# A change to a kernel

A Trainium2 kernel in raw Bass. Each change is traced through the code before it is run; then its result is given, and at the end why.

## The inputs

From the reference program:

~~~python
kernel_name = 'mk_xattn_seq_d2_seqx_r4_ddf4c1'
~~~

The reference program's inputs, by name, type and shape:

~~~text
x: float32 [4, 512, 256]
ctx_768: float32 [4, 1601, 192]
L0_xattn_Wq1: float32 [256, 1024]
L0_xattn_Wk1: float32 [256, 1024]
L0_xattn_Wv1: float32 [256, 1024]
L0_xattn_Wo1: float32 [1024, 256]
L0_xattn_bo1: float32 [256]
L0_xattn_Wq2: float32 [256, 1024]
L0_xattn_Wk2: float32 [192, 1024]
L0_xattn_Wv2: float32 [192, 1024]
L0_xattn_Wo2: float32 [1024, 256]
L0_xattn_bo2: float32 [256]
L0_xattn_Wp: float32 [256, 2048]
L0_xattn_bp: float32 [2048]
L0_xattn_Wf: float32 [1024, 256]
L0_xattn_bf: float32 [256]
L0_xattn_g1: float32 [256]
L0_xattn_b1: float32 [256]
L0_xattn_g2: float32 [256]
L0_xattn_b2: float32 [256]
L0_xattn_g3: float32 [256]
L0_xattn_b3: float32 [256]
L1_xattn_sq_w: float32 [256, 256]
L1_xattn_sk_w: float32 [256, 256]
L1_xattn_sv_w: float32 [256, 256]
L1_xattn_so_w: float32 [256, 256]
L1_xattn_so_b: float32 [256]
L1_xattn_cq_w: float32 [256, 256]
L1_xattn_ck_w: float32 [192, 256]
L1_xattn_cv_w: float32 [192, 256]
L1_xattn_co_w: float32 [256, 256]
L1_xattn_co_b: float32 [256]
L1_xattn_n1_g: float32 [256]
L1_xattn_n1_b: float32 [256]
L1_xattn_n2_g: float32 [256]
L1_xattn_n2_b: float32 [256]
L1_xattn_n3_g: float32 [256]
L1_xattn_n3_b: float32 [256]
L1_xattn_n4_g: float32 [256]
L1_xattn_n4_b: float32 [256]
L1_xattn_f1_w1: float32 [256, 1024]
L1_xattn_f1_b1: float32 [1024]
L1_xattn_f1_w2: float32 [1024, 256]
L1_xattn_f1_b2: float32 [256]
L1_xattn_f2_w1: float32 [256, 1024]
L1_xattn_f2_b1: float32 [1024]
L1_xattn_f2_w2: float32 [1024, 256]
L1_xattn_f2_b2: float32 [256]
~~~

## The kernel

This version passes the check below. Parts that the changes do not touch are left out, as marked.

~~~python
from contextlib import ExitStack
import concourse.bass as bass
from concourse import mybir
F32 = mybir.dt.float32
F32R = mybir.dt.float32r
ALU = mybir.AluOpType
ACT = mybir.ActivationFunctionType
AX = mybir.AxisListType
P = 128
B = 4
NQ = 512
DIM = 256
KT = DIM // P
# ... lines 14 to 62 left out
class Program:
    def __init__(self, nc, ins, out, keep):
# ... lines 65 to 79 left out
        self.mean_ones = self.sbuf("mean_ones", [P, P], F32)
# ... lines 81 to 84 left out
    def sem(self, name):
        handle = self.phase_sems.enter_context(self.nc.semaphore(name))
        self.handles.append(handle)
        return handle
# ... lines 89 to 95 left out
    def vcol(self, name, t):
        at = VEC_AT[name] + t
        return self.vec[:, at:at + 1]
def setup_phase(pr):
# ... lines 100 to 102 left out
    with ExitStack() as st:
# ... lines 104 to 109 left out
        def _(pool):
            nc.gpsimd.memset(pr.ones[:], 1.0)
            nc.gpsimd.memset(pr.mean_ones[:], 1.0 / DIM)
# ... lines 113 to 120 left out
def project_phase(pr, name, after=None, ff=None, attn=None, x_in=None, x_out=None):
# ... lines 122 to 132 left out
    AHEAD = {("mean", 0), ("var", 0), ("scale", 0), ("shift", 0), ("after", 0), ("after", 1), ("residual", 0)}
    prologue = [("after", 0), ("after", 1), ("residual", 0)] * bool(after)
    prologue += [("mean", 0), ("var", 0), ("scale", 0), ("shift", 0)]
# ... lines 136 to 141 left out
    if ff and attn and cross:
        order = (gates[:1] + [("context", 0)] + gates[1:] + [("after", 0)] + outs + [("mean", 1), ("swap_x", 0)]
                 + ks[:2] + [("var", 1), ("after", 1)] + ks[2:4] + [("scale", 1)] + ks[4:6] + [("shift", 1)]
                 + ks[6:] + [("residual", 0)] + qs + [("mean", 0)] + vs[:3] + [("var", 0)] + vs[3:6]
                 + [("scale", 0)] + vs[6:8] + [("shift", 0)] + vs[8:])
    elif ff and attn:
        order = (gates + [("after", 0)] + outs + [("mean", 1), ("swap_x", 0), ("var", 1), ("after", 1),
                                 ("scale", 1), ("shift", 1), ("residual", 0)] + qs[:1] + [("mean", 0)] + qs[1:]
                 + ks[:1] + [("var", 0)] + ks[1:] + vs[:2] + [("scale", 0), ("shift", 0)] + vs[2:])
    elif attn and cross:
        order = ([("swap_x", 0)] + qs[:4] + [("context", 0)] + qs[4:] + [("after", 0), ("after", 1),
                 ("residual", 0)] + kvs[:2] + [("mean", 0)] + kvs[2:5] + [("var", 0)] + kvs[5:8] + [("scale", 0)]
                 + kvs[8:10] + [("shift", 0)] + kvs[10:])
    elif attn:
        order = ([("swap_x", 0)] + qs[:4] + [("mean", 0)] + qs[4:6] + [("var", 0)] + qs[6:] + kvs[:5]
                 + [("scale", 0)] + kvs[5:] + [("shift", 0)])
    else:
        order = gates + [("after", 0)] + outs + [("swap_x", 0), ("after", 1), ("residual", 0), ("mean", 0),
                                                 ("var", 0), ("scale", 0), ("shift", 0)]
    last_order = [s for s in order if s not in AHEAD]
    def d_tiles(kind):
        return {"mean": 1, "var": 1, "q": 1, "k": 1, "out": 1, "gate": int(geglu)}.get(kind, 0)
# ... lines 164 to 166 left out
    ND, NA = sum(d_tiles(k) for k, _ in order), sum(a_tiles(k) for k, _ in order)
    GR = 2 if geglu else 3
    NAB = 2 if after else 4
# ... lines 170 to 175 left out
    def ln_no(ln, b):
# ... lines 177 to 179 left out
    def sem(what):
        return pr.sem(f"{name}_{what}")
# ... lines 182 to 185 left out
    d_tile, d_read, a_tile, a_read = sem("d_tile"), sem("d_read"), sem("a_tile"), sem("a_read")
# ... lines 187 to 189 left out
    squared, inverted, rooted, scaled = sem("squared"), sem("inverted"), sem("rooted"), sem("scaled")
# ... lines 191 to 195 left out
    with ExitStack() as st:
# ... lines 197 to 215 left out
        xc, sq = sb("xc", [P, KT, NQ]), sb("sq", [P, KT, NQ])
        ud = sq if ff and attn else sb("ud", [P, KT, NQ])
        var, dev = sb("var", [P, NQ]), sb("dev", [P, NQ])
# ... lines 219 to 232 left out
        ps = st.enter_context(nc.psum_tensor(f"{name}_ps", [P, 8, BANK], F32))
        pieces, split_by = [], {}
        for which, hi, lo, p, t, n in weights:
            src = pr.ins[which].rearrange("(t p) n -> p t n", p=p)
            for_context = cross and which in attn[4:6]
            step = 1 if for_context else max(1, 1024 // n)
            for t0 in range(0, t, step):
                for n0 in range(0, n, 1024):
# ... lines 241 to 243 left out
                    pieces.append((src[:, t0:t1, n0:n1], hi[:, t0:t1, n0:n1], lo[:, t0:t1, n0:n1],
                                   p, t1 - t0, n1 - n0, stacked))
            split_by[which] = len(pieces)
        rooms = [t[:, 0:2].rearrange("p k n -> p (k n)")
                 for t in [xc, sq] + ([] if ff and attn else [ud]) + ([gate] if ff else [])
# ... lines 249 to 279 left out
        def _(sp):
# ... lines 281 to 292 left out
            def store_split(b, step, d, scr, m, c0, w):
                n = split_no[step]
                sp.wait_ge(d_read, 1 + d_count(b, d) + 1)
                for part, src in zip(scr, (sp_hi, sp_lo)):
                    sp.dma_start(rows_of(part, b, m, c0, w), words(src[:, n % SPL, 0:w]))\
                        .then_inc(split_stored[n % SPL], 16)
            def element(b, steps, more):
# ... lines 300 to 303 left out
                for kind, m in steps:
                    if kind == "swap_x":
                        if x_out is not None:
                            sp.wait_ge(d_read, 1 + d_count(b, d))
                            sp.dma_start(x_out[bass.ds(b, 1)].rearrange("b p t n -> (b p) t n"), x[:])\
                                .then_inc(x_stored, 16)
                        elif more:
                            sp.wait_ge(d_read, 1 + d_count(b, d))
# ... lines 312 to 367 left out
        def _(pe):
            def element(b, steps):
                nxt = 0 if b is None else b + 1
                d = ac = 0
                def d_bank():
                    if b is not None:
                        pe.wait_ge(d_read, 1 + d_count(b, max(d - 3, 0)))
# ... lines 375 to 378 left out
                def statistic(src):
                    out = d_bank()
                    for kt in range(KT):
                        last = nc.tensor.matmul(out, pr.mean_ones[:], src[:, kt, :],
                                                start=(kt == 0), stop=(kt == KT - 1))
                    last.then_inc(d_tile, 1)
                for kind, m in steps:
# ... lines 386 to 394 left out
                    elif kind == "mean":
                        if m:
                            pe.wait_ge(d_read, 1 + d_count(b, d))
# ... lines 398 to 401 left out
                        statistic(x)
                    elif kind == "var":
                        pe.wait_ge(squared, 2 * ln_no(m, of) + 2)
                        statistic(sq)
                    elif kind == "gate":
                        if m == 0:
                            pe.wait_ge(w_split, split_by[ff[5]])
                            pe.wait_ge(z_done, ln_no(0, b) + 1)
# ... lines 410 to 412 left out
                        if geglu:
                            product3(d_bank(), w1, (slice(m * P, (m + 1) * P),), z[0], (slice(None),), KT)\
                                .then_inc(d_tile, 1)
                    elif kind == "out":
                        pe.wait_ge(u_lo, 1 + (b + 1) * FT)
                        product3(d_bank(), w2, (slice(m * P, (m + 1) * P),), u, (slice(None),), FT)\
                            .then_inc(d_tile, 1)
                    elif kind in ("q", "k", "v"):
                        pe.wait_ge(w_split, len(pieces))
                        if kind == "q" or not cross:
                            pe.wait_ge(z_done, ln_no(last_ln(), b) + 1)
                            src = z[-1]
                        else:
                            pe.wait_ge(ctx_split, b + 1)
                        if kind == "q":
                            product3(d_bank(), wq, (slice(m * P, (m + 1) * P),), src, (slice(None),), KT)\
                                .then_inc(d_tile, 1)
                        elif kind == "k":
# ... lines 431 to 434 left out
                            else:
                                last = product3(out, wk, (rows,), src, (cols,), KT)
                            last.then_inc(d_tile, 1)
                        else:
                            r = a.chunk_rows(m)
                            for hf in range(vhalf):
# ... lines 441 to 444 left out
                                else:
                                    last = product3(out, src, (rows,), wv, (cols,), KT)
# ... lines 447 to 456 left out
        def _(act):
            def element(b, steps):
                nxt = 0 if b is None else b + 1
                d = ac = 0
                def u_round(m):
                    if geglu:
                        act.wait_ge(d_read, 1 + d_count(b, m + 1))
# ... lines 464 to 466 left out
                for kind, m in steps:
                    of = nxt if m == 0 else b
                    if kind == "mean":
                        for n, half in enumerate(HALVES):
                            act.wait_ge(centred, 2 * ln_no(m, of) + n + 1)
                            nc.scalar.activation(sq[:, :, half], xc[:, :, half], ACT.Square).then_inc(squared, 1)
                    elif kind == "scale":
                        for n, half in enumerate(HALVES):
                            act.wait_ge(inverted, 2 * ln_no(m, of) + n + 1)
                            nc.scalar.activation(dev[:, half], var[:, half], ACT.Sqrt).then_inc(rooted, 1)
                    elif kind == "shift":
                        act.wait_ge(d_tile, d_count(b, d))
                        if b is not None and ac:
                            act.wait_ge(a_tile, b * NA + ac)
                        for n, half in enumerate(HALVES):
                            act.wait_ge(scaled, 2 * ln_no(m, of) + n + 1)
# ... lines 483 to 486 left out
                    elif kind == "gate":
                        act.wait_ge(a_tile, b * NA + ac + 1)
                        if geglu:
                            act.wait_ge(d_read, 1 + d_count(b, max(m - 1, 0)))
# ... lines 491 to 501 left out
                    elif kind in ("q", "k"):
                        n, w = split_no[kind, m], NQ if kind == "q" else k_place(m)[2]
                        act.wait_ge(d_tile, d_count(b, d) + 1)
                        act.wait_ge(split_stored[n % SPL], 1 + 32 * (b * uses[n % SPL] + n // SPL))
                        nc.scalar.copy(sp_hi[:, n % SPL, 0:w], ps[:, d % 4, 0:w]).then_inc(hi_done, 1)
                    elif kind == "v":
# ... lines 508 to 511 left out
                        for hf in range(vhalf):
                            act.wait_ge(a_tile, b * NA + ac + hf + 1)
                            src = ps[0:r, 4 + (ac + hf) % NAB, 0:vw]
                            if a.layer == 0:
                                dst = v_sb[0:r, m % VPL, hf * vw:(hf + 1) * vw]
                            else:
                                dst = v_sb[0:r, m % VPL, :].rearrange("p (h m) -> p h m", m=32)[:, :, 0:16]
                                src = src.rearrange("p (h m) -> p h m", m=16)
                            nc.scalar.copy(dst, src).then_inc(a_read, 1)
# ... lines 521 to 532 left out
        def _(dve):
            def element(b, steps):
                nxt = 0 if b is None else b + 1
                d = 0
                def tile_here():
                    dve.wait_ge(d_tile, d_count(b, d) + 1)
# ... lines 539 to 543 left out
                for kind, m in steps:
                    of = nxt if m == 0 else b
                    if kind == "residual":
# ... lines 547 to 549 left out
                        for t in range(KT):
                            dve.wait_ge(r_tile, KT * nxt + t + 1)
                            nc.vector.scalar_tensor_tensor(out=x[:, t, :], in0=ps[:, 6 + t, :],
                                                           scalar=pr.vcol(after[2], t), in1=x_from[:, t, :],
                                                           op0=ALU.add, op1=ALU.add).then_inc(r_read, 1)
                    elif kind == "mean":
                        mean = tile_here()
                        for half in HALVES:
                            for kt in range(KT):
                                last = nc.vector.tensor_tensor(xc[:, kt, half], x[:, kt, half], mean[:, half],
                                                               ALU.subtract)
                            last.then_inc(centred, 1)
                        dve.wait_ge(centred, 2 * ln_no(m, of) + 2)
                        dve.sem_inc(d_read, 1)
                    elif kind == "var":
                        nc.vector.tensor_scalar(var[:], tile_here(), EPS, None, ALU.add).then_inc(d_read, 1)
                        dve.wait_ge(d_read, 1 + d_count(b, d) + 1)
                        for half in HALVES:
                            nc.vector.reciprocal(var[:, half], var[:, half]).then_inc(inverted, 1)
                    elif kind == "scale":
                        for n, half in enumerate(HALVES):
                            dve.wait_ge(rooted, 2 * ln_no(m, of) + n + 1)
# ... lines 572 to 577 left out
                    elif kind == "shift":
                        for n, half in enumerate(HALVES):
                            dve.wait_ge(z_hi_done, 2 * ln_no(m, of) + n + 1)
                            for kt in range(KT):
                                last = nc.vector.scalar_tensor_tensor(
                                    out=z[m][1][:, kt, half], in0=ud[:, kt, half],
                                    scalar=pr.vcol(ln_vectors[m][1], kt), in1=z[m][0][:, kt, half].bitcast(F32),
                                    op0=ALU.add, op1=ALU.subtract)
                        last.then_inc(z_done, 1)
                    elif kind == "gate":
                        if geglu:
# ... lines 589 to 591 left out
                            nc.vector.scalar_tensor_tensor(
                                out=uf[:, m % GR, :], in0=t, scalar=pr.vcol(ff[4], m), in1=gate[:, m % GR, :],
                                op0=ALU.add, op1=ALU.mult).then_inc(d_read, 1)
# ... lines 595 to 602 left out
                    elif kind == "out":
                        nc.vector.scalar_tensor_tensor(out=x[:, m, :], in0=tile_here(), scalar=pr.vcol(ff[6], m),
                                                       in1=x[:, m, :], op0=ALU.add, op1=ALU.add)\
                            .then_inc(d_read, 1)
                    elif kind in ("q", "k"):
# ... lines 608 to 610 left out
                        nc.vector.tensor_tensor(sp_lo[:, n % SPL, 0:w], t[:, 0:w],
                                                sp_hi[:, n % SPL, 0:w].bitcast(F32), ALU.subtract)\
                            .then_inc(d_read, 1)
                    d += d_tiles(kind)
            dve.sem_inc(d_read, 1)
# ... lines 616 to 629 left out
def feed_phase(pr, name, after, ff, attn=None, x_in=None, x_out=None):
# ... lines 631 to 651 left out
    def of(b, steps):
        return [(kind, m, b) for kind, m in steps] if 0 <= b < B else []
# ... lines 654 to 657 left out
    def window_plain(b):
        return (gates(b + 1, 0, 3) + front(b + 2) + gates(b + 1, 3, 4) + norm(0, b + 2, "mean")
                + gates(b + 1, 4, 6) + norm(0, b + 2, "var") + gates(b + 1, 6, FT) + of(b + 1, outs[:1])
                + norm(0, b + 2, "scale") + of(b + 1, outs[1:2]) + norm(0, b + 2, "shift") + of(b + 1, outs[2:]))
    def window_self(b):
        held = of(b - 1, qs + ks) if b == LAST else []
        held_v = of(b - 1, vs) if b == LAST else []
        now = b if b != LAST - 1 else B
        return (gates(b + 1, 0, 1) + norm(1, b, "mean") + gates(b + 1, 1, 4) + held + norm(1, b, "var")
                + gates(b + 1, 4, 5) + norm(1, b, "scale") + front(b + 2) + held_v + gates(b + 1, 5, 7)
                + norm(1, b, "shift") + gates(b + 1, 7, FT) + of(b + 1, outs[:1]) + norm(0, b + 2, "mean") + of(now, qs + ks)
                + norm(0, b + 2, "var") + of(now, vs) + norm(0, b + 2, "scale") + of(b + 1, outs[1:2])
                + norm(0, b + 2, "shift") + of(b + 1, outs[2:]))
    def window_cross(b):
        held, now = (b, B) if b == LAST else (B, b if b else B)
        return (gates(b + 1, 0, 1) + norm(1, b, "mean") + of(b if b else B, [("context", 0)]) + gates(b + 1, 1, 2)
                + of(b if b else B, [("context", 1)]) + gates(b + 1, 2, 4) + of(held, kvs[:9]) + norm(1, b, "var")
                + of(held, kvs[9:15]) + gates(b + 1, 4, 6) + norm(1, b, "scale") + of(held, kvs[15:])
                + front(b + 2) + gates(b + 1, 6, FT) + of(b + 1, outs[:1]) + norm(1, b, "shift")
                + norm(0, b + 2, "mean") + of(now, kvs[:13]) + norm(0, b + 2, "var")
                + of(now, kvs[13:]) + of(now + 1, [("load_context", 0)]) + of(b, qs) + norm(0, b + 2, "scale")
                + of(b + 1, outs[1:2]) + norm(0, b + 2, "shift") + of(b + 1, outs[2:]))
    def takes_d(kind):
        return kind in ("after", "mean", "var", "q", "k", "out") or (kind == "gate" and geglu)
    def takes_a(kind):
        return kind in ("gate", "v")
    ND, NA = 4, 4
    GR = 2 if geglu else 3
    SPL = 4 if cross else 3
    VPL = 8 if cross else 4
    NR = 8
    OP = 2
    def sem(what):
        return pr.sem(f"{name}_{what}")
    w_hi, w_split = sem("w_hi"), sem("w_split")
    x_loaded, o_loaded, x_stored = sem("x_loaded"), sem("o_loaded"), sem("x_stored")
    o_first = [sem(f"o_first{n}") for n in range(ko // OP)]
    w_raw = [sem(f"w_raw{s}") for s in range(NR)]
    ctx_loaded, ctx_hi_done, ctx_split = sem("ctx_loaded"), sem("ctx_hi_done"), sem("ctx_split")
# ... lines 697 to 702 stand in the diff
    split_stored = [sem(f"split_stored{s}") for s in range(SPL)]
    v_stored = [sem(f"v_stored{s}") for s in range(VPL)]
    pad_done = sem("pad_done")
    with ExitStack() as st:
        def sb(what, shape, dt=F32):
            return st.enter_context(nc.sbuf_tensor(f"{name}_{what}", shape, dt))
        weights = []
        def weight(which, p, t, n):
            pair = [sb(f"{which}_{h}", [p, t, n], F32R) for h in ("hi", "lo")]
            weights.append((which, pair[0], pair[1], p, t, n))
            return pair
        wo = weight(after[1], P, ko, DIM)
        if cross:
            wk = weight(attn[4], P, KT, a.inner)
            wv = weight(attn[5], P, KT, a.inner)
        w1 = weight(ff[3], P, KT, FF * (1 + geglu))
        w2 = weight(ff[5], P, FT, DIM)
        if attn:
            wq = weight(attn[3], P, KT, a.inner)
            if not cross:
                wk = weight(attn[4], P, KT, a.inner)
                wv = weight(attn[5], P, KT, a.inner)
        x = [sb(f"x{n}", [P, KT, NQ]) for n in range(2)]
        x_from = sb("x_from", [P, KT, NQ])
        xc, sq = sb("xc", [P, KT, NQ]), sb("sq", [P, KT, NQ])
        ud = sq
        var = sb("var", [P, NQ])
        z = [[sb(f"z{ln}_{h}", [P, KT, NQ], F32R) for h in ("hi", "lo")] for ln in range(1 + bool(attn))]
        ln_vectors = [x_[1:3] for x_ in (ff, attn) if x_]
        o = [sb(f"o_{h}", [P, ko, NQ], F32R) for h in ("hi", "lo")]
        with nc.sbuf_tensor(f"{name}_w_raw", [P, NR, 1024], F32) as raw_rooms:
            pass
# ... lines 735 to 744 left out
        ps = st.enter_context(nc.psum_tensor(f"{name}_ps", [P, ND + NA, BANK], F32))
        pieces, split_by = [], {}
        for which, hi, lo, p, t, n in weights:
            src = pr.ins[which].rearrange("(t p) n -> p t n", p=p)
            for_context = cross and which in attn[4:6]
            step = 1 if for_context else max(1, 1024 // n)
            for t0 in range(0, t, step):
                for n0 in range(0, n, 1024):
                    t1, n1 = min(t, t0 + step), min(n, n0 + 1024)
                    stacked = for_context and t0 == 1
                    pieces.append((src[:, t0:t1, n0:n1], hi[:, t0:t1, n0:n1], lo[:, t0:t1, n0:n1],
                                   p, t1 - t0, n1 - n0, stacked))
            split_by[which] = len(pieces)
        def raw_piece(i):
            p, t, n = pieces[i][3:6]
            return raw_rooms[0:p, i % NR, 0:t * n].rearrange("p (t n) -> p t n", t=t)
        def split(first, last):
            return [("piece", i, 0) for i in range(split_by[first] if first else 0, split_by[last])]
        w_o, w_1, w_last = after[1], ff[3], weights[-1][0]
        steps = split(None, w_o) + front(0)
        if cross:
            steps += split(w_o, attn[5]) + norm(0, 0, "mean") + of(0, [("context", 0), ("context", 1)])
            steps += norm(0, 0, "var") + of(0, kvs[:6]) + split(attn[5], w_last) + norm(0, 0, "scale")
            steps += of(0, kvs[6:12]) + norm(0, 0, "shift") + of(0, kvs[12:]) + of(1, [("load_context", 0)])
            steps += front(1) + gates(0, 0, 2) + norm(0, 1, "mean") + gates(0, 2, 5) + norm(0, 1, "var")
            steps += gates(0, 5, FT) + of(0, outs[:1]) + norm(0, 1, "scale") + of(0, outs[1:2])
            steps += norm(0, 1, "shift") + of(0, outs[2:])
            for b in range(B):
                steps += window_cross(b)
        elif attn:
            steps += norm(0, 0, "mean") + split(w_o, w_1) + norm(0, 0, "var") + split(w_1, w_last)
            steps += norm(0, 0, "scale") + norm(0, 0, "shift") + gates(0, 0, 4) + front(1) + gates(0, 4, 5)
            steps += norm(0, 1, "mean") + gates(0, 5, 7) + norm(0, 1, "var") + gates(0, 7, FT) + of(0, outs[:1])
            steps += norm(0, 1, "scale") + of(0, outs[1:2]) + norm(0, 1, "shift") + of(0, outs[2:])
            for b in range(B):
                steps += window_self(b)
        else:
            steps += norm(0, 0, "mean") + norm(0, 0, "var") + split(w_o, w_last) + norm(0, 0, "scale")
            steps += norm(0, 0, "shift") + gates(0, 0, 3) + front(1) + gates(0, 3, 4) + norm(0, 1, "mean")
            steps += gates(0, 4, 6) + norm(0, 1, "var") + gates(0, 6, FT) + of(0, outs[:1]) + norm(0, 1, "scale")
# ... lines 785 to 790 stand in the diff
        v_no = {step: n for n, step in enumerate(s for s in steps if s[0] == "v")}
        ln_no = {step[1:]: n for n, step in enumerate(s for s in steps if s[0] == "mean")}
        ctx_last = {b: max(d_no[s] for s in steps if s[0] == "k" and s[2] == b) for b in range(B)} if cross else {}
        v_last = {b: max(a_no[s] for s in steps if s[0] == "v" and s[2] == b) for b in range(B)} if attn else {}
        def d_bank(step):
            return ps[:, d_no[step] % ND, :]
        def a_bank(step):
            return ps[:, ND + a_no[step] % NA, :]
        def gate_no(b, m):
            return b * FT + m
        block = st.enter_context(nc.Block())
        def product3(out, w, wsl, y, ysl, kts):
            n = 0
            for kt in range(kts):
                for wi, yi in ((0, 0), (0, 1), (1, 0)):
                    last = nc.tensor.matmul(out, w[wi][(slice(None), kt) + wsl], y[yi][(slice(None), kt) + ysl],
                                            start=(n == 0), stop=(n == 3 * kts - 1))
                    n += 1
            return last
        def product5(out, x_, xsl, y, ysl):
            pairs = [(x_[0][:, 0], y[0][:, 0]), (x_[0][:, 0], y[1][:, 0]), (x_[1][:, 0], y[0][:, 0]),
                     (x_[0][:, 1], y[0][:, 1])]
            rest = (x_[0], y[1]) if x_ is not c else (x_[1], y[0])
            pairs.append(tuple(t[:, 1] for t in rest))
            for n, (p_, r_) in enumerate(pairs):
                last = nc.tensor.matmul(out, p_[:, xsl], r_[:, ysl], start=(n == 0), stop=(n == 4))
            return last
        @block.sync
        def _(sp):
            def load_x(b):
                sp.dma_start(x_from[:], x_in[b]).then_inc(x_loaded, 16)
            def load_o(b):
                for h in range(2):
# ... lines 824 to 827 left out
            def store_split(step, scr, m, c0, w):
                n, b = split_no[step], step[2]
                sp.wait_ge(d_read, d_no[step] + 1)
                for part, src in zip(scr, (sp_hi, sp_lo)):
                    flat = part.rearrange("(b g) r s -> b (g r) s", b=B)
                    sp.dma_start(flat[b, m * P:(m + 1) * P, c0:c0 + w], words(src[:, n % SPL, 0:w]))\
# ... lines 834 to 849 left out
            for step in steps:
                kind, m, b = step
                if kind == "after" and m == 1 and b < LAST:
                    sp.wait_ge(d_tile, d_no[step] + 1)
                    load_o(b + 1)
                elif kind == "residual" and b < LAST:
                    sp.wait_ge(x_summed, KT * (b + 1))
                    load_x(b + 1)
                elif kind == "load_context":
                    sp.wait_ge(d_tile, ctx_last[b - 1] + 1)
                    sp.wait_ge(a_tile, v_last[b - 1] + 1)
                    load_context(b)
                elif kind == "store_x":
                    for t in ([slice(0, KT)] if b < LAST else [slice(t, t + 1) for t in range(KT)]):
                        sp.wait_ge(d_read, d_no["out", t.stop - 1, b] + 1)
                        sp.dma_start(x_out[b][:, t], x[b % 2][:, t]).then_inc(x_stored, 16)
                elif kind == "q":
                    store_split(step, pr.q[a.name], m, 0, NQ)
                elif kind == "k":
                    store_split(step, pr.k[a.name], *k_place(m))
                elif kind == "v":
                    sp.wait_ge(a_read, a_no[step] + 1)
                    r, n = a.chunk_rows(m), v_no[step]
                    dst = pr.v[a.name][b * a.groups_b:(b + 1) * a.groups_b, 0:r, m, :]
                    sp.dma_start(dst.rearrange("g p m -> p g m"),
                                 v_sb[0:r, n % VPL, :].rearrange("p (g m) -> p g m", m=P))\
                        .then_inc(v_stored[n % VPL], 16)
            sp.wait_ge(x_stored, 16 * (B - 1 + KT))
            if attn:
                for s in range(SPL):
                    sp.wait_ge(split_stored[s], 32 * len(range(s, len(split_no), SPL)))
                for s in range(VPL):
                    sp.wait_ge(v_stored[s], 16 * len(range(s, len(v_no), VPL)))
        @block.gpsimd
        def _(pool):
            pr.clear_old(pool)
            if attn:
                pad = v_sb[:].rearrange("p s (h m) -> p (s h) m", m=32)
                nc.gpsimd.memset(pad[:, :, 16:32], 0.0).then_inc(pad_done, 1)
                pool.wait_ge(pad_done, 1)
                nc.gpsimd.memset(pad[:, :, 16:17], 1.0).then_inc(pad_done, 1)
        @block.tensor
        def _(pe):
            def free_d(step):
                if d_no[step] >= ND:
                    pe.wait_ge(d_read, d_no[step] - ND + 1)
                return d_bank(step)
            def free_a(step):
# ... lines 898 to 907 stand in the diff
                    if m:
                        continue
                    pe.wait_ge(w_split, split_by[w_o])
                    for kt in range(ko):
                        if kt % OP == 0:
                            pe.wait_ge(o_first[kt // OP], 32)
                        for t in range(KT):
                            for wi, yi in ((0, 0), (0, 1), (1, 0)):
                                last = nc.tensor.matmul(d_bank(("after", t, b)), wo[wi][:, kt, t * P:(t + 1) * P],
                                                        o[yi][:, kt], start=(kt + wi + yi == 0),
                                                        stop=(kt == ko - 1 and wi == 1))
                            if kt == ko - 1:
                                last.then_inc(d_tile, 1)
                elif kind == "after":
                    if m == 0:
# ... lines 923 to 936 stand in the diff
                        pe.wait_ge(z_done, ln_no[0, b] + 1)
                    g0 = FF * geglu + m * P
                    product3(free_a(step), w1, (slice(g0, g0 + P),), z[0], (slice(None),), KT).then_inc(a_tile, 1)
                    if geglu:
                        product3(free_d(step), w1, (slice(m * P, (m + 1) * P),), z[0], (slice(None),), KT)\
                            .then_inc(d_tile, 1)
                elif kind == "out":
                    if m == 0:
                        pe.wait_ge(w_split, split_by[ff[5]])
                    out = free_d(step)
                    for kt in range(FT):
                        if m == 0:
                            pe.wait_ge(u_lo, b * FT + kt + 1)
                        for wi, yi in ((0, 0), (0, 1), (1, 0)):
                            last = nc.tensor.matmul(out, w2[wi][:, kt, m * P:(m + 1) * P], u[yi][:, kt],
                                                    start=(kt + wi + yi == 0), stop=(kt == FT - 1 and wi == 1))
                    last.then_inc(d_tile, 1)
                elif kind in ("q", "k", "v"):
                    pe.wait_ge(w_split, split_by[attn["qkv".index(kind) + 3]])
                    if kind == "q" or not cross:
                        pe.wait_ge(z_done, ln_no[1, b] + 1)
                    else:
                        pe.wait_ge(ctx_split, KT * (b + 1))
                    if kind == "q":
                        product3(free_d(step), wq, (slice(m * P, (m + 1) * P),), z[1], (slice(None),), KT)\
                            .then_inc(d_tile, 1)
                    elif kind == "k":
                        t, c0, w = k_place(m)
                        rows, cols, out = slice(t * P, (t + 1) * P), slice(c0, c0 + w), free_d(step)[:, 0:w]
                        if cross:
                            last = product5(out, wk, rows, c, cols)
                        else:
                            last = product3(out, wk, (rows,), z[1], (cols,), KT)
                        last.then_inc(d_tile, 1)
# ... lines 971 to 979 left out
        def _(act):
            def u_round(b, m):
                if m == 0 and b == 0:
                    act.wait_ge(w_split, len(pieces))
                if geglu:
                    act.wait_ge(d_read, d_no["gate", m, b] + 1)
# ... lines 986 to 988 left out
            for step in steps:
# ... lines 990 to 993 left out
                elif kind == "mean":
                    for n, half in enumerate(HALVES):
                        act.wait_ge(centred, 2 * ln_no[m, b] + n + 1)
                        nc.scalar.activation(sq[:, :, half], xc[:, :, half], ACT.Square).then_inc(squared, 1)
                elif kind == "scale":
                    for n, half in enumerate(HALVES):
                        act.wait_ge(inverted, 2 * ln_no[m, b] + n + 1)
                        nc.scalar.activation(var[:, half], var[:, half], ACT.Sqrt).then_inc(rooted, 1)
                elif kind == "shift":
                    if m == 0 and b:
                        act.wait_ge(a_tile, a_no["gate", FT - 1, b - 1] + 1)
                        if geglu:
                            act.wait_ge(d_tile, d_no["gate", FT - 1, b - 1] + 1)
                    elif m and b and cross:
                        act.wait_ge(d_tile, d_no["q", qt - 1, b - 1] + 1)
                    elif m and b:
                        act.wait_ge(d_tile, d_no["k", len(ks) - 1, b - 1] + 1)
                        act.wait_ge(a_tile, v_last[b - 1] + 1)
                    for n, half in enumerate(HALVES):
                        act.wait_ge(scaled, 2 * ln_no[m, b] + n + 1)
# ... lines 1014 to 1017 left out
                elif kind == "gate":
                    g = gate_no(b, m)
                    act.wait_ge(a_tile, a_no[step] + 1)
                    if g >= GR and geglu:
                        act.wait_ge(d_read, d_no["gate", (g - GR) % FT, (g - GR) // FT] + 1)
# ... lines 1023 to 1033 left out
                elif kind in ("q", "k"):
                    n, w = split_no[step], NQ if kind == "q" else k_place(m)[2]
                    act.wait_ge(d_tile, d_no[step] + 1)
# ... lines 1037 to 1039 left out
                elif kind == "v":
# ... lines 1041 to 1043 left out
                        act.wait_ge(v_stored[n % VPL], 16 * (n // VPL))
                    act.wait_ge(a_tile, a_no[step] + 1)
                    dst = v_sb[0:r, n % VPL, :].rearrange("p (h m) -> p h m", m=32)[:, :, 0:16]
                    src = a_bank(step)[0:r, 0:vw].rearrange("p (h m) -> p h m", m=16)
                    nc.scalar.copy(dst, src).then_inc(a_read, 1)
        @block.vector
        def _(dve):
            def u_low(b, m):
                dve.wait_ge(u_hi, gate_no(b, m) + 1)
                nc.vector.tensor_tensor(u[1][:, m, :], uf[:, gate_no(b, m) % GR, :], u[0][:, m, :].bitcast(F32),
                                        ALU.subtract).then_inc(u_lo, 1)
            for step in steps:
                kind, m, b = step
                xb = x[b % 2]
                if step in d_no and kind != "after":
                    dve.wait_ge(d_tile, d_no[step] + 1)
                if kind == "piece":
                    dve.wait_ge(w_hi, m + 1)
                    hi, lo, stacked = pieces[m][1], pieces[m][2], pieces[m][6]
                    if stacked:
                        nc.vector.tensor_tensor(hi[CREST:P], raw_piece(m)[CREST:P], hi[CREST:P].bitcast(F32),
                                                ALU.subtract).then_inc(w_split, 1)
                    else:
                        nc.vector.tensor_tensor(lo, raw_piece(m), hi.bitcast(F32), ALU.subtract).then_inc(w_split, 1)
                elif kind == "residual":
                    dve.wait_ge(x_loaded, 16 * (b + 1))
                    if b >= 2:
                        dve.wait_ge(x_stored, 16 * (b - 1))
                    for t in range(KT):
                        dve.wait_ge(d_tile, d_no["after", t, b] + 1)
                        nc.vector.scalar_tensor_tensor(out=xb[:, t, :], in0=d_bank(("after", t, b)),
                                                       scalar=pr.vcol(after[2], t), in1=x_from[:, t, :],
# ... lines 1076 to 1081 stand in the diff
                        for kt in range(KT):
                            last = nc.vector.tensor_tensor(xc[:, kt, half], xb[:, kt, half], mean[:, half],
                                                           ALU.subtract)
                        last.then_inc(centred, 1)
                    dve.wait_ge(centred, 2 * ln_no[m, b] + 2)
                    dve.sem_inc(d_read, 1)
                elif kind == "var":
                    nc.vector.tensor_scalar(var[:], d_bank(step), EPS, None, ALU.add).then_inc(d_read, 1)
                    dve.wait_ge(d_read, d_no[step] + 1)
                    for half in HALVES:
                        nc.vector.reciprocal(var[:, half], var[:, half]).then_inc(inverted, 1)
                elif kind == "scale":
                    for n, half in enumerate(HALVES):
                        dve.wait_ge(rooted, 2 * ln_no[m, b] + n + 1)
                        for kt in range(KT):
                            last = nc.vector.scalar_tensor_tensor(
                                out=ud[:, kt, half], in0=xc[:, kt, half], scalar=pr.vcol(ln_vectors[m][0], kt),
                                in1=var[:, half], op0=ALU.mult, op1=ALU.mult)
                        last.then_inc(scaled, 1)
                elif kind == "shift":
                    for n, half in enumerate(HALVES):
                        dve.wait_ge(z_hi_done, 2 * ln_no[m, b] + n + 1)
                        for kt in range(KT):
                            last = nc.vector.scalar_tensor_tensor(
                                out=z[m][1][:, kt, half], in0=ud[:, kt, half], scalar=pr.vcol(ln_vectors[m][1], kt),
                                in1=z[m][0][:, kt, half].bitcast(F32), op0=ALU.add, op1=ALU.subtract)
                    last.then_inc(z_done, 1)
                elif kind == "gate":
                    g = gate_no(b, m)
                    if geglu:
                        dve.wait_ge(a_read, a_no[step] + 1)
                        if g >= GR:
                            dve.wait_ge(u_lo, g - GR + 1)
                        nc.vector.scalar_tensor_tensor(
                            out=uf[:, g % GR, :], in0=d_bank(step), scalar=pr.vcol(ff[4], m), in1=gate[:, g % GR, :],
                            op0=ALU.add, op1=ALU.mult).then_inc(d_read, 1)
                    if m:
                        u_low(b, m - 1)
                elif kind == "gate_end":
                    u_low(b, FT - 1)
                elif kind == "context":
                    dve.wait_ge(ctx_hi_done, KT * b + m + 1)
                    nc.vector.tensor_tensor(c[1][:, m], ctx_raw[:, m], c[0][:, m].bitcast(F32), ALU.subtract)\
                        .then_inc(ctx_split, 1)
# ... lines 1126 to 1131 stand in the diff
                    nc.vector.tensor_tensor(sp_lo[:, n % SPL, 0:w], d_bank(step)[:, 0:w],
                                            sp_hi[:, n % SPL, 0:w].bitcast(F32), ALU.subtract).then_inc(d_read, 1)
def attend_narrow(pr, name, a):
    nc = pr.nc
    pr.start_phase()
    NC, KP, S, NB, NG = a.NC, a.kp, a.keys, a.NB, a.NG
    SLOTS = 3 if a.cross else 4
    RC = 4
    PAIRS = 2 * 4 * NB
    NI = 2 * PAIRS
    E = 4 * NC
    BANKS = 7
    LEAD = 4 if a.cross else 5
    OS = 3
    T = NG * NC
    HALF = NQ // 2
    LAST = a.chunk_rows(NC - 1)
    NV = 1 + (LAST < P)
    TURN_AT, INVERT_AT = NC + 2, NC + 4 if a.cross else NC + 3
    HIGH_AT = NC + 10 if a.cross else NC + 6
    def pairs_by(tau):
        return min(NG * PAIRS, -(-PAIRS * (NC + LEAD + tau + 1) // NC))
    def cut(tau):
        return (pairs_by(tau - 1) + pairs_by(tau) + 1) // 2
    def unit_of(p):
        return next(tau for tau in range(-1, T) if p < pairs_by(tau))
    def score_place(e):
        tau, j = e // 4, e % 4 // 2
        return e + 2 * (cut(tau) if j else pairs_by(tau - 1))
    unit_at = [unit_of(p) for p in range(NG * PAIRS)]
    def item_place(g):
        tau = unit_at[g // 2]
# ... lines 1164 to 1168 left out
    def sem(what):
        return pr.sem(f"{name}_{what}")
# ... lines 1171 to 1182 left out
    with ExitStack() as st:
# ... lines 1184 to 1206 left out
        def _(sp):
# ... lines 1208 to 1256 left out
            def store(n):
# ... lines 1258 to 1261 left out
                for dst, src in zip(pr.o[a.name], (o_hi, o_lo)):
                    sp.dma_start(dst[n], words(src[:, n % OS, :])).then_inc(o_stored[n % OS], 16)
            def at(step, n):
# ... lines 1265 to 1273 left out
            for i in range(NG + 3):
                if a.cross:
                    at(load_kq, i + SLOTS - 1)
                    at(load_sums, i - 1)
                    at(load_v, i + SLOTS - 1)
                    at(store_inverses, i - 1)
                    at(load_inverses, i - 1)
                    at(store_maxima, i + 1)
                    at(load_maxima, i + 1)
                    at(store, i - 1)
                else:
                    at(load_maxima, i + 1)
                    at(load_kq, i + SLOTS - 1)
                    at(load_v, i + SLOTS - 1)
                    at(store_maxima, i + 2)
                    at(store, i - 3)
# ... lines 1290 to 1314 left out
        def _(pe):
# ... lines 1316 to 1319 left out
            def maxima(p0, p1):
                for g in range(2 * p0, 2 * p1):
# ... lines 1322 to 1328 left out
                    rows, at = slice(64 * r, 64 * r + 63), a.block_at[nb]
                    nc.tensor.matmul(ring[:, n % BANKS, 0:a.blk], qst[i % SLOTS][rows, j, t * P:(t + 1) * P],
                                     kst[i % SLOTS][rows, j, at:at + a.blk], start=True, stop=True)\
# ... lines 1332 to 1476 left out
def attend_wide(pr, name, a):
# ... lines 1478 to 1516 left out
    def sem(what):
        return pr.sem(f"{name}_{what}")
# ... lines 1519 to 1529 left out
    with ExitStack() as st:
# ... lines 1531 to 1556 left out
        def _(sp):
# ... lines 1558 to 1569 left out
            def load_second(n):
                s, k_hi, q_lo = n % SLOTS, pr.k[a.name][0][n], pr.q[a.name][1][n]
                for dst, src in ((k2[s], k_hi), (q2[s], q_lo)):
                    sp.dma_start(words(dst[0:64]), src.rearrange("(h r) s -> r h s", h=2)).then_inc(loaded2[s], 16)
# ... lines 1574 to 1590 left out
            def store(n):
                sp.wait_ge(o_lo_done, n + 1)
                for dst, src in zip(pr.o[a.name], (o_hi, o_lo)):
                    sp.dma_start(dst[n], words(src[:, n % OS, :])).then_inc(o_stored[n % OS], 16)
            def at(step, n):
# ... lines 1596 to 1609 left out
            for i in range(NG + 3):
                if a.cross:
                    at(load_kq, i + SLOTS - 1)
                    at(load_second, i + SLOTS - 1)
                    at(load_v, i + SLOTS - 1)
                    at(store_maxima, i + 1)
                    at(load_maxima, i + 1)
                    at(store, i - 1)
                else:
                    at(load_kq, i + SLOTS - 1)
                    at(load_second, i + SLOTS - 1)
                    at(load_v, i + SLOTS - 1)
                    at(store, i - 3)
# ... lines 1623 to 1625 left out
        def _(pool):
# ... lines 1627 to 1632 left out
            def add(i, m):
# ... lines 1634 to 1642 left out
                nc.gpsimd.tensor_tensor(prob_sum[:, h], prob_of(i * NCP + cp, h), other, ALU.add)\
                    .then_inc(pool_sum, 1)
            def merge(i, h):
# ... lines 1646 to 1648 left out
                nc.gpsimd.tensor_tensor(chunk_sum[:, i % CS, h, :], prob_sum[:, h, 0, :], prob_sum[:, h, 1, :], ALU.add)\
                    .then_inc(merged, 1)
            for i in range(NG):
                for m in range(len(pool_sums)):
                    add(i, m)
# ... lines 1654 to 1656 left out
        def _(pe):
# ... lines 1658 to 1662 left out
            def maxima(p0, p1):
                for p in range(p0, p1):
# ... lines 1665 to 1667 left out
                    for h in range(2):
                        g = 2 * p + h
                        bank_free((True, g))
                        rows, at = slice(64 * h, 64 * h + 64), a.block_at[nb]
                        nc.tensor.matmul(ring[:, max_bank(g), 0:a.blk], qst[i % SLOTS][rows, h, t * P:(t + 1) * P],
                                         kst[i % SLOTS][rows, h, at:at + a.blk], start=True, stop=True)\
# ... lines 1674 to 1726 left out
        def _(act):
# ... lines 1728 to 1747 left out
            def prob_free(w, h):
# ... lines 1749 to 1751 left out
                if one in pool_sums:
                    act.wait_ge(pool_sum, i * len(pool_sums) + pool_sums.index(one) + 1)
# ... lines 1754 to 1778 left out
        def _(dve):
# ... lines 1780 to 1807 left out
            def last_sum(i):
# ... lines 1809 to 1812 left out
                nc.vector.tensor_tensor(prob_sum[0:rows, :, 0, :], prob_sum[0:rows, :, 0, :],
                                        prob[0:rows, (i * NCP + cp) % RC, :, 0, :], ALU.add).then_inc(dve_sum, 1)
            def last_merge(i):
# ... lines 1816 to 1818 left out
                nc.vector.tensor_tensor(chunk_sum[:, i % CS], prob_sum[:, :, 0, :], prob_sum[:, :, 1, :], ALU.add)\
# ... lines 1820 to 1830 left out
            def late(step, half, at):
                if half >= at and (half - at) % (2 * NCP) == 0 and (half - at) // (2 * NCP) < NG:
                    step((half - at) // (2 * NCP))
# ... lines 1834 to 1850 left out
        pr = Program(nc, ins, out, keep)
# ... lines 1852 to 1872 left out
def kernel(**inputs):
# ... lines 1874 to 1897 left out
    ins = {n: nc.dram_tensor(n + "_in", t.shape, _mybir.dt.from_np(t.dtype), kind="ExternalInput").ap()
# ... lines 1899 to 1904 left out
~~~

## The check

Each version is built for the chip and then run in the instruction-level simulator with its race detector on. The run must end, and the outputs must be finite and agree with the reference within bounds. A version can fail by a data race, a semaphore race, a deadlock, NaN or inf, wrong values, a read of memory that it has not written, or a refusal by the build. The simulator fills memory that was never written with NaN and refuses most reads of bytes that still belong to an earlier tile.

## Change 1, to the kernel above

~~~diff
--- before.py
+++ after.py
@@ -697,6 +697,7 @@
     d_tile, d_read, a_tile, a_read = sem("d_tile"), sem("d_read"), sem("a_tile"), sem("a_read")
     HALVES = [slice(0, NQ // 2), slice(NQ // 2, NQ)]
     x_summed, centred = sem("x_summed"), sem("centred")
+    added, squares_added = sem("added"), sem("squares_added")
     squared, inverted, rooted, scaled = sem("squared"), sem("inverted"), sem("rooted"), sem("scaled")
     z_hi_done, z_done = sem("z_hi_done"), sem("z_done")
     u_hi, u_lo, hi_done = sem("u_hi"), sem("u_lo"), sem("hi_done")
@@ -785,6 +786,8 @@
             steps += of(0, outs[1:2]) + norm(0, 1, "shift") + of(0, outs[2:])
             for b in range(LAST):
                 steps += window_plain(b)
+        for step in [s for s in steps if s[0] == "mean"]:
+            steps.insert(steps.index(step) + 2, ("sum",) + step[1:])
         d_no = {step: n for n, step in enumerate(s for s in steps if takes_d(s[0]))}
         a_no = {step: n for n, step in enumerate(s for s in steps if takes_a(s[0]))}
         split_no = {step: n for n, step in enumerate(s for s in steps if s[0] in "qk")}
@@ -898,10 +901,8 @@
                 if a_no[step] >= NA:
                     pe.wait_ge(a_read, a_no[step] - NA + 1)
                 return a_bank(step)
-            def statistic(out, src):
-                for kt in range(KT):
-                    last = nc.tensor.matmul(out, pr.mean_ones[:], src[:, kt, :], start=(kt == 0), stop=(kt == KT - 1))
-                last.then_inc(d_tile, 1)
+            def statistic(out):
+                nc.tensor.matmul(out, pr.mean_ones[:], var[:], start=True, stop=True).then_inc(d_tile, 1)
             for step in steps:
                 kind, m, b = step
                 if kind == "after" and b == 0:
@@ -923,14 +924,11 @@
                         pe.wait_ge(o_loaded, 32 * b)
                     product3(free_d(step), wo, (slice(m * P, (m + 1) * P),), o, (slice(None),), ko).then_inc(d_tile, 1)
                 elif kind == "mean":
-                    if m:
-                        pe.wait_ge(d_read, d_no["out", KT - 1, b] + 1)
-                    else:
-                        pe.wait_ge(x_summed, KT * (b + 1))
-                    statistic(free_d(step), x[b % 2])
+                    pe.wait_ge(added, ln_no[m, b] + 1)
+                    statistic(free_d(step))
                 elif kind == "var":
-                    pe.wait_ge(squared, 2 * ln_no[m, b] + 2)
-                    statistic(free_d(step), sq)
+                    pe.wait_ge(squares_added, ln_no[m, b] + 1)
+                    statistic(free_d(step))
                 elif kind == "gate":
                     if m == 0:
                         pe.wait_ge(w_split, split_by[w_1])
@@ -1076,6 +1074,10 @@
                                                        op0=ALU.add, op1=ALU.add).then_inc(x_summed, 1)
                     dve.wait_ge(x_summed, KT * (b + 1))
                     dve.sem_inc(d_read, KT)
+                    nc.vector.tensor_tensor(var[:], xb[:, 0], xb[:, 1], ALU.add).then_inc(added, 1)
+                elif kind == "sum":
+                    dve.wait_ge(squared, 2 * ln_no[m, b] + 2)
+                    nc.vector.tensor_tensor(var[:], sq[:, 0], sq[:, 1], ALU.add).then_inc(squares_added, 1)
                 elif kind == "mean":
                     mean = d_bank(step)
                     for half in HALVES:
@@ -1126,6 +1128,9 @@
                 elif kind == "out":
                     nc.vector.scalar_tensor_tensor(out=xb[:, m, :], in0=d_bank(step), scalar=pr.vcol(ff[6], m),
                                                    in1=xb[:, m, :], op0=ALU.add, op1=ALU.add).then_inc(d_read, 1)
+                    if m == KT - 1 and attn:
+                        dve.wait_ge(d_read, d_no[step] + 1)
+                        nc.vector.tensor_tensor(var[:], xb[:, 0], xb[:, 1], ALU.add).then_inc(added, 1)
                 elif kind in ("q", "k"):
                     n, w = split_no[step], NQ if kind == "q" else k_place(m)[2]
                     dve.wait_ge(hi_done, n + 1)
~~~

### Trace

1. The diff, hunk by hunk, all inside `feed_phase`.
- Hunk 1: new semaphores `added` and `squares_added`.
- Hunk 2: for every `mean` step, a `("sum", ln, b)` step is inserted at `steps.index(step) + 2`, before `d_no`, `a_no` and the other tables are built.
- Hunk 3: `statistic(out)` becomes one matmul of `mean_ones` against `var` [128, 512], in place of KT=2 matmuls over `x` or `sq`.
- Hunk 4: the PE waits for `mean` and `var` become `added` and `squares_added`, each at `ln_no + 1`; the waits on `x_summed`, `d_read` and `squared` go.
- Hunk 5: DVE `residual` writes `var` = x0 + x1 and increments `added`; the new DVE `sum` waits `squared` and writes `var` = sq0 + sq1.
- Hunk 6: DVE `out` with m = 1, when `attn` is set, waits its own `d_read` and writes the same x sum into `var`.

2. Semaphores. Does the k-th `added` belong to the k-th `mean`? In the self branch the order is residual 0 (1), mean(0,0) with ln 0; residual 1 (2), mean(0,1) with ln 1; out 1 of b=0 (3), mean(1,0) with ln 2. In window 0, front(2) gives 4 and mean(0,2) is ln 3; then out 1 of b=1 gives 5 and mean(1,1) is ln 4. Near the end, front(4) is empty and the remaining sums come from `out`. The total is 8 sums for 8 means. The plain branch has 4 residuals and 4 means, and the `and attn` guard keeps `out` from adding more. This reads `front` as carrying one residual and `outs` as carrying out 1 once; their definitions are left out. The counts agree, and only DVE increments either semaphore.

3. Operands. `var` is F32 in SBUF, and the matmul writes 512 fp32 columns, one PSUM bank by the Trainium skill's PSUM page. The mean of 256 rows equals `mean_ones` (1/256) applied to the sum of the two halves, so the value is right. DVE `tensor_tensor` on SBUF operands is legal. `var` is visible to the nested functions and is written by DVE before each matmul, behind a semaphore.

4. Reuse of `var`. Could the residual sum overwrite a live `var`? In `window_self`, `front(b + 2)` follows `norm(1, b, "scale")`. That DVE step has waited on `rooted` and is the last reader, and the new add comes behind `dve.wait_ge(x_summed, KT * (b + 1))`, whose increments are on later DVE instructions. Likewise out 1 of b+1 follows `norm(0, b + 2, "scale")`, and its sum is consumed by mean(1,b+1) before the next front. Within one LN, DVE `mean` waits `d_tile` before `sum` can write `var`, so the PE read of the first sum is over. DVE `var` waits `d_tile` before its `tensor_scalar`, so the PE read of the second sum is over as well. These close by `dve.wait_ge(d_tile, d_no[step] + 1)`.

5. Read-after-write on DVE. In `residual` the new add follows `dve.wait_ge(x_summed, KT * (b + 1))`, so x is complete. In `out`, `dve.wait_ge(d_read, d_no[step] + 1)` covers the write of half 1, and half 0 was counted earlier in the same sequence. The `sum` read of `sq` follows `squared` at 2·ln + 2, the count after both ACT halves. The later write of `ud` (the same buffer as `sq`) in `scale` comes after `rooted`, which depends on the PE var matmul and hence on `squares_added`. No open hazard remains here.

6. Placement of `sum`. The insertion takes index i of `mean` and inserts at i+2, so exactly one original step stands between them. Is that step ever `var` itself?
- Self prologue: `norm(0, 0, "mean") + split(w_o, w_1) + norm(0, 0, "var")`. `split` gives at least one piece of w1, so the order is mean, piece, sum.
- `window_self`: after mean(1,b) come `gates(b + 1, 1, 4)`; at b=3 these are empty, but `held` is `of(2, qs + ks)`. After mean(0,b+2), with b = 0 or 1, come the q and k steps of b. The order is right.
- Cross prologue: mean, context 0, sum, context 1, var. The order is right. mean(0,1) is followed by `gates(0, 2, 5)`.
- `window_cross(0)`: `held, now = (b, B) if b == LAST else (B, b if b else B)` gives now = 4. The text is `norm(0, b + 2, "mean") + of(now, kvs[:13]) + norm(0, b + 2, "var")`, and `of(4, ...)` returns `[]` because 4 < B is false. So mean(0,2) and var(0,2) are adjacent.
- Plain prologue: `steps += norm(0, 0, "mean") + norm(0, 0, "var") + split(w_o, w_last)`. The two are adjacent again.

The definition of `norm` is left out; `ln_no` takes its steps as ("mean", ln, b), and every call names one kind. On that reading an adjacent pair becomes mean, var, sum.

7. Following the adjacent case in the plain prologue, ln_no = 0. The DVE list is mean(0,0), var(0,0), sum(0,0). After mean, DVE reaches `var` and stops at `dve.wait_ge(d_tile, d_no[step] + 1)`, because `takes_d` includes "var". That increment comes only from the PE's `statistic` for the same step. PE stands at `pe.wait_ge(squares_added, ln_no[m, b] + 1)`, a wait for 1. The sole increment of `squares_added` is in DVE's `sum(0,0)`, which lies behind the blocked `var` in DVE's stream. ACT has finished its squares but cannot help. PE waits for DVE and DVE waits for PE, on every schedule.

8. The same in `window_cross(0)`: PE var(0,2) needs `squares_added` at ln_no(0,2) + 1. Earlier sums bring it only to ln_no(0,2), since one sum belongs to each mean. DVE sits in var(0,2) waiting for `d_tile`. It is the same cycle.

9. Does a branch with an adjacent pair run? The calls of `feed_phase` are left out. Only the self branch escapes. The kernel is a cross-attention one, and `attn=None` is the default suited to a last feed-forward layer, so at least one of the other two is very likely used.

10. Other loops over `steps`. "sum" is not a substring of "qk", so `split_no` is untouched; `takes_d` and `takes_a` give it no bank; the printed chains on the other engines have no branch that matches it. Nothing fails here.

11. Weighing. Buffer reuse, counts and arithmetic hold up. The one fault is the fixed offset of 2, which puts `sum` behind `var` wherever the two statistics are adjacent, and there the wait cycle is certain. The forecast is that the run stops with PE on `squares_added` and DVE on `d_tile`.

Verdict before the run: it deadlocks (chance of passing: 5 in 100).

### Result

The version deadlocked.

~~~text
DeadlockException: Deadlock detected!
simulate(): machine quiescent with 9 timeline(s) still parked — deadlock:
  Core 0: DVE waits for PE, PE waits for DVE.
  The program has branches, so an instruction said to be still to come may never run.
  Core 0: DVE is stuck at I-31293 (TensorScalarPtr, kernel.py:1091): p3_d_tile (Sem195) is 23 and must be >= 24. PE I-29543 (Matmult, kernel.py:905) would add 1, but comes 1 instruction after I-29542, where PE is stuck; 48 more instructions would add to it.
  Core 0: PE is stuck at I-29542 (EventSemaphore, just before kernel.py:905): p3_squares_added (Sem188) is 3 and must be >= 4. DVE I-31298 (TensorTensor, kernel.py:1080) would add 1, but comes 3 instructions after I-31293, where DVE is stuck; 4 more instructions would add to it.
  Core 0: ACT is stuck at I-30680 (EventSemaphore, just before kernel.py:1037): p3_d_tile (Sem195) is 23 and must be >= 25. PE I-29543 (Matmult, kernel.py:905) would add 1, but comes 1 instruction after I-29542, where PE is stuck; 48 more instructions would add to it.
  Core 0: SP is stuck at I-28853 (DMACopy, kernel.py:836): p3_d_read (Sem194) is 23 and must be >= 25. DVE I-31293 (TensorScalarPtr, kernel.py:1091) would add 1, but DVE is stuck at it; 47 more instructions would add to it.
  Core 0: PL is stuck at I-31596 (EventSem
~~~

## Trying a fix

Step 8 of the trace found this cycle. PE needs p3_squares_added at 4, that is ln 3, var(0,2); DVE needs p3_d_tile at 24 before its sum. The insertion must never pass the matching `var`; capping the offset supplies that for the plain prologue too.

~~~diff
--- before.py
+++ after.py
@@ -788,5 +788,6 @@
                 steps += window_plain(b)
         for step in [s for s in steps if s[0] == "mean"]:
-            steps.insert(steps.index(step) + 2, ("sum",) + step[1:])
+            at = min(steps.index(step) + 2, steps.index(("var",) + step[1:]))
+            steps.insert(at, ("sum",) + step[1:])
         d_no = {step: n for n, step in enumerate(s for s in steps if takes_d(s[0]))}
         a_no = {step: n for n, step in enumerate(s for s in steps if takes_a(s[0]))}
~~~

An adjacent pair now becomes mean, sum, var, so DVE raises `squares_added` before it waits for the PE's var tile; ACT needs only `centred` for the squares. Other placements stay as they were. No residual or `out` add stands between a mean and its var, so `var` keeps one sum at a time. The risk left is a hazard in left-out lines or a later phase that the deadlock hid. Chance of passing: 88 in 100.

The patched version passed the check.

The pass confirms that the cap breaks the cycle where mean(0,2) and var(0,2) meet. It does not show whether a plain phase ran, since the `feed_phase` calls are left out, and the patched version was not run on a chip. The patch cures the fault and keeps every other placement. It gives up only the step meant to stand between `mean` and `sum`, in adjacent pairs, where there is none to use.

## Why change 1 failed

The deciding rule, from the code and message, is that DVE must issue the `sum` before its own wait on PE's var tile. The kernel before the change had PE wait on ACT's `squared`, so in an adjacent pair no DVE step after `mean` had to precede the var matmul. The Trainium skill's PSUM page calls VectorE's queue strict FIFO, and its hang page lists unsatisfiable waits as a cause, so a chip would hang too (not run).

The trace in hindsight. The forecast was right. Step 6 decided it, by expanding `now` to 4 in `window_cross(0)`, and step 8 names the cycle that the run met. Step 7 works out the plain prologue, which this run did not show: there the count would be 0 against 1, and the message has 3 plus 5 increments to come, 8 in all, which fits two norms for each of 4 elements. Step 9 guessed at the left-out phase calls; the result settles that a cross phase runs. Steps 2 and 6 lean on the unprinted `front` and `norm`. The buffer reuse in steps 4 and 5 is supported by the pass of the patched version.

To carry over. When a step is inserted at a fixed offset in a schedule shared by several engines, expand every branch, empty pieces included, and check that the producer still precedes its own engine's wait on the consumer's result.
